# A change to a kernel

A Trainium2 kernel in raw Bass. Each change is traced through the code before it is run; then its result is given, and at the end why.

## The inputs

The reference program's inputs, by name, type and shape:

~~~text
L0_attn_hidden_states: float32 [16, 256, 128]
L0_attn_Wq: float32 [128, 128]
L0_attn_bq: float32 [128]
L0_attn_Wk: float32 [128, 128]
L0_attn_bk: float32 [128]
L0_attn_Wv: float32 [128, 128]
L0_attn_bv: float32 [128]
L0_attn_Wfq: float32 [128, 128]
L0_attn_bfq: float32 [128]
L0_attn_Wfk: float32 [128, 128]
L0_attn_bfk: float32 [128]
L0_ffn_norm_scale: float32 [128]
L0_ffn_gate_w: float32 [32, 128]
L0_ffn_gate_b: float32 [32]
L0_ffn_w1: float32 [32, 256, 128]
L0_ffn_b1: float32 [32, 256]
L0_ffn_w2: float32 [32, 128, 128]
L0_ffn_b2: float32 [32, 128]
~~~

## The kernel

This version passes the check below. Parts that the changes do not touch are left out, as marked.

~~~python
from contextlib import ExitStack
import concourse.bass as bass
from concourse import mybir
P = 128
H = 128
NTOK = 4096
NTILE = NTOK // P
NCHUNK = 2
CT = NTILE // NCHUNK
NE = 32
TOPK = 4
PAIRS = CT * TOPK
GT = 4
EW = 3 * H
ST = -(-(CT * TOPK + NE - 1) // (2 * GT)) * 2 * GT
NG = ST // GT
GW = GT * H
SLOTS = ST * P
# ... lines 19 to 24 left out
NRG = CT // GT
# ... lines 26 to 28 left out
NGF = NCHUNK * NG
# ... lines 30 to 35 left out
STORE_LAG = 6
# ... lines 37 to 39 left out
ACT = mybir.ActivationFunctionType
F32 = mybir.dt.float32
# ... lines 42 to 47 stand in the diff
        body(k, k % 2, k // 2)
    for first, stop, run in ((lead, cut or n, body), (cut or n, n, late)):
# ... lines 50 to 58 left out
def wait_count(eng, sem, count):
    if not isinstance(count, int) or count > 0:
        eng.wait_ge(sem, count)
def build(nc, x, wq, bq, wk, bk, wvT, bv, wfqT, bfq, wfkT, bfk,
          nscale, gwT, gate_b, w12T, b1, b2, out, xs, ys):
    with ExitStack() as ctx:
        def sb(name, shape, dt=F32):
            return ctx.enter_context(nc.sbuf_tensor(name, shape, dt))
# ... lines 67 to 76 stand in the diff
        swish = sb("swish", [P, 2, GW])
        hid = sb("hid", [P, 2, GW])
        hidT = sb("hidT", [P, 2, GW])
        yrow = sb("yrow", [P, 2, GW])
# ... lines 81 to 83 left out
        before = sb("before", [P, P], BF16)
        ones = sb("ones", [P, P], BF16)
# ... lines 86 to 94 left out
        gw = sb("gw", [P, NE])
        gb_f = sb("gb_f", [96, NE])
# ... lines 97 to 103 stand in the diff
        wq_s = sb("wq_s", [P, H])
        wk_s = sb("wk_s", [P, H])
        wfq_s = sb("wfq_s", [P, H])
        wfk_s = sb("wfk_s", [P, H])
# ... lines 108 to 114 stand in the diff
        dif = sb("dif", [P, CT])
        var = sb("var", [P, CT])
        vq = sb("vq", [P, 2 * CT])
        rs = sb("rs", [P, 2 * CT])
        nshift = sb("nshift", [P, CT])
# ... lines 120 to 137 left out
        pos = sb("pos", [P, PAIRS], I32)
        pos_a = sb("pos_a", [P, PAIRS], I32)
        pos_b = sb("pos_b", [P, PAIRS], I32)
        row = sb("row", [P, NCHUNK * PAIRS], I32)
        dlog = sb("dlog", [P, PAIRS])
        elog = sb("elog", [P, PAIRS])
# ... lines 144 to 150 stand in the diff
        ssum = sb("ssum", [P, 2, 4])
        vext = sb("vext", [P, 2, 2, H + 2])
        qT = hidT[:, 1].rearrange("p (s n) -> p s n", s=2)
        kvd = sb("kvd", [P, 2, KVW])
        weightsT = [[glulin[:, 0].rearrange("p s n -> p (s n)"), glulin[:, 1].rearrange("p s n -> p (s n)")],
                    [xT[:].rearrange("p s n -> p (s n)"), hidT[:].rearrange("p s n -> p (s n)")]]
        drec = sb("drec", [P, 2, NHEAD])
# ... lines 158 to 165 stand in the diff
        SPAN = PS[0:NE, 4, 2:3]
        BASE = PS[:, 4, 4:4 + NE]
        EID = PS[0:1, 4, 64:64 + ST]
        EXPERT = PS[:, 7, 384:384 + NE]
        WTOP = [PS[:, 5, 256 + c * PAIRS:256 + (c + 1) * PAIRS] for c in range(NCHUNK)]
        KV = PS[:, 6, 0:H + 2]
        CTX = PS[:, 7, 0:2 * KVW].rearrange("p (a n) -> p a n", a=2)
        x_loaded = [sem(f"x_loaded{g}") for g in range(NRG)]
# ... lines 174 to 189 left out
        u_done = sem("u_done")
        u2_done = sem("u2_done")
# ... lines 192 to 195 left out
        b2_copied = sem("b2_copied")
        b2_done = sem("b2_done")
        b2_added = sem("b2_added")
        uT_done = sem("uT_done")
# ... lines 200 to 214 left out
        scattered = [sem(f"scattered{c}") for c in range(NCHUNK)]
        xrow_loaded = [sem(f"xrow_loaded{r}") for r in range(2)]
# ... lines 217 to 223 stand in the diff
        swish_ready = sem("swish_ready")
        hid_ready = sem("hid_ready")
        hidT_ready = sem("hidT_ready")
        yrow_ready = sem("yrow_ready")
# ... lines 228 to 250 left out
        attn_done = sem("attn_done")
        based = sem("based")
# ... lines 253 to 259 stand in the diff
        ZW = PAIRS // 2 * H
        NZ = SLOTS * H // (P * ZW)
# ... lines 262 to 264 left out
        def w1_pair(k):
            return W[:, bass.ds(k * (2 * EW), 2 * EW)].rearrange("p (e n) -> p e n", n=EW)[:, :, 0:2 * H]
        block = ctx.enter_context(nc.Block())
        @block.sync
        def _(sp):
# ... lines 270 to 273 left out
            sp.dma_start(scale_col[:], nscale).then_inc(router_loaded, 16)
            sp.dma_start(gw[:], gwT).then_inc(router_loaded, 16)
            sp.dma_start(gb_f[:], gate_b.partition_broadcast(96)).then_inc(router_loaded, 16)
            for r in range(3):
                sp.dma_start(b1_f[NE * r:NE * r + NE, :], b1).then_inc(b_loaded, 16)
            for k in range(TOPK):
                sp.dma_start(b2_s[NE * k:NE * k + NE, :], b2).then_inc(b_loaded, 16)
            sp.wait_ge(zero_ready, 1)
            for c in range(NCHUNK):
# ... lines 283 to 286 left out
                if c == 0:
# ... lines 288 to 290 left out
                    sp.dma_start(W[:], w12T).then_inc(w_loaded, 16)
                    for dst, src in ((wq_s, wq), (wk_s, wk), (wfq_s, wfqT), (wfk_s, wfkT)):
                        sp.dma_start(dst[:], src).then_inc(attn_loaded, 16)
                    sp.dma_start(qkvW[:, 2 * H:3 * H], wvT).then_inc(attn_loaded, 16)
                    sp.dma_start(bqk_s[:, 0:1], bq).then_inc(attn_loaded, 16)
                    sp.dma_start(bqk_s[:, 1:2], bk).then_inc(attn_loaded, 16)
                    for n, src in enumerate((bfq, bfk, bv)):
                        sp.dma_start(abias_f[:, n * H:(n + 1) * H], src.partition_broadcast(96)).then_inc(attn_loaded, 16)
                    sp.wait_ge(bias_ready, 2)
                    for q in range(3):
                        sp.dma_start(b1_3[q:q + 1, :].rearrange("o (e n) -> o e n", n=2 * H),
# ... lines 302 to 310 stand in the diff
                    sp.dma_start(ys_v[c][bass.ds(k, 1)].rearrange("g p n -> (g p) n"), yrow[:, r, :])\
                        .then_inc(yrow_stored[r], 16)
                lead = STORE_LAG + 2
                held = {1: (NG - 5, NG - 4), 2: (NG - 3,), 3: (NG - 2,), 4: (NG - 1,)}
                for c in range(NCHUNK):
                    if c:
                        store(c - 1, NG - STORE_LAG, (NG - STORE_LAG) % 2)
                    sp.wait_ge(scattered[c], 16 * PAIRS * (f + 1))
                    for k in range(lead):
                        load(c, k, k % 2)
                        if k >= STORE_LAG:
                            store(c, k - STORE_LAG, (k - STORE_LAG) % 2)
                        for n in held.get(k, ()) if c else ():
                            store(c - 1, n, n % 2)
                    with sp.Fori(0, (NG - lead) // 2) as i:
# ... lines 326 to 332 left out
            for c in range(NCHUNK):
                for g in range(NCG):
                    sp.wait_ge(b2_added, NCHUNK + c + 1)
                    done = PAIRS * (NCHUNK + c) + CG * TOPK * (g + 1)
                    sp.wait_ge(combined, done - TOPK if done == PAIRS * NPHASE else done)
# ... lines 338 to 341 left out
            sp.wait_ge(combined, PAIRS * NPHASE)
            sp.dma_start(out_v[NTILE // CG - 1][:, CG - 1], X[:, (NTILE - 1) * H:NTILE * H]).then_inc(out_stored, 16)
            sp.wait_ge(out_stored, 16 * (NCHUNK * NCG + 1))
        @block.gpsimd
        def _(pool):
            made = [0]
            def step(ins):
                made[0] += 1
                ins.then_inc(const_step, 1)
# ... lines 351 to 385 left out
            for q in range(NRG):
# ... lines 387 to 391 left out
                with nc.allow_low_precision(reason="sums of at most one 1, then of at most four"):
# ... lines 393 to 396 left out
                    if q < NRG - 1:
                        pool.wait_ge(mask_ready, q + 1)
                        wait_count(pool, tsum_ready, q)
                        g.tensor_tensor(halves[:], m[:, 0:2 * NE], m[:, 2 * NE:4 * NE], ALU.add).then_inc(halves_ready, 1)
                        pool.wait_ge(halves_ready, q + 1)
# ... lines 402 to 416 stand in the diff
                if 20 <= i < 32 and (i - 20) % 3 == 0:
                    pool.wait_ge(mask_ready, NRG + (i - 20) // 3 + 1)
                elif i == 31:
                    pool.wait_ge(counted, NCHUNK)
                elif i == 33:
                    pool.wait_ge(based, 2 * NCHUNK)
                elif i == 35:
# ... lines 424 to 428 left out
                elif i == 58:
                    pool.wait_ge(b2_done, 1)
                elif i == 61:
                    pool.wait_ge(b2_added, 1)
            def keep_to_attention(c, i):
                ph = NCHUNK + c
                k, part = divmod((i - 9 - 2 * c) * 355 // 100, 10)
# ... lines 436 to 439 left out
                elif i == 47 or i == 49:
                    pool.wait_ge(logits_done, ph * NRG + (i - 45) // 2)
                elif 53 <= i < 53 + 2 * NRG and i % 2:
                    pool.wait_ge(mask_ready, ph * NRG + (i - 51) // 2)
                elif i == 61:
                    pool.wait_ge(counted, ph + 1)
            def keep_to_b2(i):
                if i == 16:
                    pool.wait_ge(b2_copied, 4 * NCHUNK)
                elif i == 20 or i == 24:
# ... lines 450 to 461 stand in the diff
                        pool.wait_ge(rows_ready, GT)
                    for k in range(TOPK):
                        if c:
                            keep_to_experts(ph // NCHUNK, 0, t * TOPK + k)
                        elif ph:
                            keep_to_attention(1, t * TOPK + k)
                        else:
# ... lines 469 to 476 stand in the diff
                for r in range(2):
                    pool.wait_ge(yrow_stored[r], 16 * (NG // 2) * (ph + 1))
# ... lines 479 to 481 left out
                for t in range(CT):
                    if ph and t % CG == 0:
                        pool.wait_ge(combined, PAIRS * (ph - 1) + TOPK * (t + CG))
# ... lines 485 to 504 left out
        def _(act):
# ... lines 506 to 509 left out
            def route(ph, n):
# ... lines 511 to 522 stand in the diff
                    act.wait_ge(router_loaded, 16 * NROUTER)
                for q in range(NRG):
                    Q = ph * NRG + q
                    act.wait_ge(uT_done, Q + 1)
                    wait_count(act, logits_done, Q - 1)
# ... lines 528 to 533 stand in the diff
                    if t in SCALAR_TILES:
                        act.wait_ge(u_done, CT // 2 * ph + SCALAR_TILES.index(t) + 1)
                    else:
                        act.wait_ge(u2_done, CT // 2 * ph + VECTOR_TILES.index(t) + 1)
                    a.activation(xt, xt, ACT.Identity, scale=bscale[:, t:t + 1], bias=bshift[:, t:t + 1])\
                        .then_inc(base_done, 1)
# ... lines 540 to 617 stand in the diff
                    for j in range(4):
                        step(i * 4 + (8 + j), j % 2, i * 2 + (8 + j) // 2)
                seam()
                for k in range(NG + 3, NG + 8):
                    step(k, k % 2, k // 2)
                with act.Fori(0, (NGF - NG - 8) // 4) as i:
# ... lines 624 to 626 left out
            def attention(c, n):
# ... lines 628 to 630 left out
                def norm_rows(k, s):
                    wait_count(act, qkv_turned, k + (a0 - 1))
                    for i in range(2):
                        t = k * 2 + i
                        a.activation(arow[:, s, i * H:(i + 1) * H], X[:, bass.ds((t + c * CT) * H, H)], ACT.Identity,
                                     scale=rs[:, bass.ds(t, 1)], bias=nshift[:, bass.ds(t, 1)]).then_inc(arow_ready, 1)
                def step(k, r, m):
                    s = 1 - r
                    if live(k, -1, NB):
                        norm_rows(k + 1, s)
                    if live(k, 0, NB):
                        act.wait_ge(qkv_turned, k + (a0 + 1))
                        a.activation(aT[:, r, :], PS[:, 0, 0:2 * H], ACT.Copy).then_inc(aT_ready, 1)
                    if live(k, 2, NB):
                        act.wait_ge(qkv_turned, k + (a0 + 1))
                        wait_count(act, ctx_kv_done, k + (b0 - 2))
                        a.activation(qT[:, r, :], PS[:, 1, 0:2 * H], ACT.Copy).then_inc(qT_ready, 1)
                    if live(k, 1, NB):
                        act.wait_ge(nmax_ready, k + n0)
                        wait_count(act, ctx_kv_done, k + (b0 - 2))
                        for i in range(4):
                            a.activation(esm[:, s, i, :], PS[:, 2 + 2 * s + i // 2, (i % 2) * H:(i % 2 + 1) * H], ACT.Exp,
                                         bias=nmax[:, s, i:i + 1], accum_out=ssum[:, s, i:i + 1]).then_inc(esm_ready, 1)
                    if c == 0 and live(k, 1, NB):
                        act.wait_ge(srec_ready, k + n0)
                        for i in range(2):
                            a.activation(vext[:, s, i, 0:H], PS[:, 2 + 2 * s + i, 2 * H:3 * H], ACT.Copy,
                                         scale=vext[:, s, i, H:H + 1]).then_inc(v_copied, 1)
# ... lines 659 to 662 left out
            def shifted_w1(k, r, m):
                act.wait_ge(shift_done, k + 1)
                a.activation(w1_pair(k), TP[r].rearrange("p (e n) -> p e n", e=2), ACT.Copy).then_inc(w_ready, 1)
            sweep(act, 0, NE // 2, 0, shifted_w1)
            def add_b2(f):
                for c in range(NCHUNK):
                    act.wait_ge(b2_turned, f * NCHUNK + c + 1)
                    for i in range(2):
                        a.activation(weightsT[c][i], PS[:, 2 * i:2 * i + 2, :].rearrange("p b n -> p (b n)"), ACT.Copy)\
                            .then_inc(b2_copied, 1)
            add_b2(0)
            experts(0)
            for c in range(NCHUNK):
                attention(c, NCHUNK + 2 * c)
                route(NCHUNK + c, NCHUNK + 2 * c + 1)
# ... lines 678 to 680 left out
        def _(dve):
# ... lines 682 to 687 left out
            def stats(t, c):
                v.bn_stats(st[:, bass.ds(t * 6, 6)], X[:, bass.ds(t * H, H)]).then_inc(stats_done[c], 1)
            def normalise(c, done, n, rows):
# ... lines 691 to 702 left out
                link(v.reciprocal(rs[:], vq[:]))
                v.scalar_tensor_tensor(nshift[:], sum2[:], -0.5, rs[:, rows], ALU.mult, ALU.mult)\
                    .then_inc(norm_ready, 1)
            def route(ph, n, between=None):
                c = ph % NCHUNK
                normalise(c, 1 if ph < NCHUNK else 3, n, slice(CT, 2 * CT))
# ... lines 709 to 719 stand in the diff
                if ph == 0:
# ... lines 721 to 724 left out
                for q in range(NRG):
                    Q = ph * NRG + q
                    tiles = range(q * GT, (q + 1) * GT)
                    dve.wait_ge(logits_done, Q + 1)
# ... lines 729 to 838 left out
            class Combine:
                def __init__(self, t, r, m, c, f):
                    self.t, self.r, self.m, self.c, self.f, self.ph = t, r, m, c, f, f * NCHUNK + c
                def add(self, j):
# ... lines 843 to 847 left out
                    xt = X[:, bass.ds(t * H + self.c * CT * H, H)]
                    v.scalar_tensor_tensor(xt, YG[:, bass.ds(t * TOPK + j, 1), :].rearrange("p o h -> p (o h)"),
                                           wtop[:, bass.ds(t * TOPK + (self.c * PAIRS + j), 1)], xt,
                                           ALU.mult, ALU.add).then_inc(combined, 1)
                def stats(self):
# ... lines 853 to 859 stand in the diff
                    def add(j):
                        if adding:
                            adding.add(j)
                    add(0)
                    if live(k, 1, NGF):
                        dve.wait_ge(multiplied, k + m0)
                        wait_count(dve, swish_ready, k + (g0 - 2))
                        v.tensor_scalar(glu[:, s, :].rearrange("p (q f) -> p q f", q=GT), h1[:, 0],
                                        LIMIT, None, ALU.min).then_inc(glu_ready, 1)
                    add(1)
                    if live(k, 1, NGF):
                        wait_count(dve, hid_ready, k + (g0 - 2))
                        v.tensor_scalar(lin[:, s, :].rearrange("p (q f) -> p q f", q=GT), h1[:, 1],
                                        -LIMIT, LIMIT, ALU.max, ALU.min).then_inc(lin_ready, 1)
                    add(2)
                    if live(k, 1, NGF):
# ... lines 876 to 882 stand in the diff
                    if adding and f == 0:
                        adding.stats()
# ... lines 885 to 895 left out
                for k in range(COMB_A + 2 * CTA, NGF + 1):
                    step(k, k % 2)
# ... lines 898 to 903 stand in the diff
                if ph == NPHASE - 1:
                    pairs[-1:] = [(stop - 2,), (stop - 1,)]
                for tiles in pairs:
                    t0, n = tiles[0], len(tiles)
                    ending = ph == NPHASE - 1 and t0 == CT - 1
                    for t in tiles:
                        dve.wait_ge(gathered[t % 2], 16 * (TOPK * ((ph * CT + t) // 2 + 1) - ending))
                    if t0 > first:
                        dve.wait_ge(combined, PAIRS * ph + TOPK * (t0 - 2))
                    for k in range(TOPK):
                        for t in tiles:
                            if k:
                                dve.wait_ge(combined, PAIRS * ph + TOPK * t0 + n * (k - 1) + t - t0 + 1)
# ... lines 917 to 919 left out
                            part = PS[:, bank, t % GT * H:(t % GT + 1) * H]
                            w = c * PAIRS + t * TOPK + k
                            v.scalar_tensor_tensor(part if k < TOPK - 1 else xt, YG[:, t * TOPK + k, :], wtop[:, w:w + 1],
                                                   part if k else xt, ALU.mult, ALU.add).then_inc(combined, 1)
                    if ph < NCHUNK:
                        for t in (t0, t0 + 1):
                            dve.wait_ge(combined, PAIRS * ph + TOPK * (t0 + 2) - 2 + t % 2 + 1)
# ... lines 927 to 1013 left out
            def add_b2(f):
# ... lines 1015 to 1026 left out
                for c in range(NCHUNK):
# ... lines 1028 to 1030 left out
                    v.tensor_tensor(xc, xc, PS[:, b:b + 4, :].rearrange("p b n -> p (b n)"), ALU.add).then_inc(b2_added, 1)
# ... lines 1032 to 1050 left out
        def _(pe):
            te = nc.tensor
            def turn(dst, src, n):
                for q in range(n):
                    last = te.transpose(dst[:, q * P:(q + 1) * P], src[:, q * H:(q + 1) * H], ident[:])
                return last
            def route(ph):
                c = ph % NCHUNK
                def turned(q):
# ... lines 1060 to 1067 stand in the diff
                    for i in range(GT):
                        te.matmul(LOG[q % 2][:, i * NE:(i + 1) * NE], tT[:, q % 2, i * P:(i + 1) * P], gw[:],
# ... lines 1070 to 1072 left out
                    te.matmul(LOG[q % 2].rearrange("p (t e) -> p t e", e=NE), parts_on[:],
                              gb_p[:].rearrange("p (o e) -> p o e", o=1).broadcast_to([96, GT, NE]), start=False, stop=True)\
                        .then_inc(logits_done, 1)
                def rank(q):
                    pe.wait_ge(mask_ready, ph * NRG + q + 1)
# ... lines 1078 to 1081 left out
                    if q == NRG - 1:
                        for i in range(GT):
                            last = te.matmul(CNT, own[i], ones[:, 0:1], start=False, stop=(i == GT - 1))
                        last.then_inc(counted, 1)
# ... lines 1086 to 1091 left out
                    if q < NRG - 1:
                        pe.wait_ge(tsum_ready, ph * (NRG - 1) + q + 1)
# ... lines 1094 to 1113 left out
                te.matmul(EID, ones[0:NE, 0:1], ended[:], start=True, stop=True).then_inc(eid_done, 1)
            def experts(f):
                g0 = f * NGF
                def experts_of(g):
                    _, es = nc.values_load_multi_w_load_instructions(
# ... lines 1119 to 1132 stand in the diff
                    wait_count(pe, glu_ready, n + (g0 - 1))
                    wait_count(pe, lin_ready, n + (g0 - 1))
                    for q in range(GT):
                        h1 = H1[r][:, q * 2 * H:(q + 1) * 2 * H]
# ... lines 1137 to 1196 stand in the diff
                def step(k, r, m):
                    s = 1 - r
                    if live(k, 1, NB):
                        pe.wait_ge(aT_ready, k + n0)
                        wait_count(pe, v_copied, (k + (n0 - 2)) * 2)
                        for i in range(2):
                            o = PS[:, 2 + 2 * s + i, 0:3 * H]
                            te.matmul(o, parts_on[:], abias_p[:], start=True, stop=False)
                            te.matmul(o, aT[:, s, i * P:(i + 1) * P], qkvW[:], start=False, stop=True)
                    if live(k, 0, NB):
                        pe.wait_ge(arow_ready, (k + (n0 + 1)) * 2)
                        wait_count(pe, aT_ready, k + n0)
                        last = turn(PS[:, 0, :], arow[:, r, :], 2)
                        if not live(k, 2, NB):
                            last.then_inc(qkv_turned, 1)
                    if live(k, 2, NB):
                        pe.wait_ge(esm_ready, (k + (n0 - 1)) * 4)
                        wait_count(pe, qT_ready, k + (n0 - 2))
                        for i in range(2):
                            last = te.transpose(PS[:, 1, i * P:(i + 1) * P], esm[:, r, 2 * i, :], ident[:])
                        last.then_inc(qkv_turned, 1)
                    if live(k, 3, NB):
                        pe.wait_ge(kvd_ready, (k + (n0 - 2)) * 2)
                        pe.wait_ge(qT_ready, k + (n0 - 2))
                        wait_count(pe, attn_done, k + (n0 - 3))
                        for i in range(2):
                            last = te.matmul(CTX[:, i, :], qT[:, s, i * P:(i + 1) * P], kvd[:, s, :],
                                             start=True, stop=True)
                        if not live(k, 2, NB):
                            last.then_inc(ctx_kv_done, 1)
                    if live(k, 2, NB):
                        pe.wait_ge(v_copied, (k + (n0 - 1)) * 2)
                        wait_count(pe, kvd_ready, (k + (n0 - 2)) * 2)
                        for i in range(2):
                            last = te.matmul(KV, esm[:, r, 2 * i + 1, :], vext[:, r, i, :], start=(i == 0), stop=(i == 1))
                        last.then_inc(ctx_kv_done, 1)
# ... lines 1233 to 1242 left out
            for n, wf in enumerate((wfq_s, wfk_s)):
                last = te.matmul(PS[0:96, 7, n * H:(n + 1) * H], bqk_s[:, n:n + 1].broadcast_to([P, 96]), wf[:],
                                 start=True, stop=True)
            last.then_inc(fold_done, 1)
            def add_b2(f):
                for c in range(NCHUNK):
# ... lines 1249 to 1251 left out
                    for b in range(NRG):
                        last = turn(PS[:, b, :], place[:, b * GW:(b + 1) * GW], GT)
                    last.then_inc(b2_turned, 1)
                for c in range(NCHUNK):
                    for i in range(2):
                        pe.wait_ge(b2_copied, 2 * (f * NCHUNK + c) + i + 1)
                        for t in range(CT // 2):
                            last = te.matmul(PS[:, (0 if c else 4) + 2 * i + t // GT, t % GT * H:(t % GT + 1) * H],
                                             weightsT[c][i][:, t * P:(t + 1) * P], b2_s[:], start=True, stop=True)
                    last.then_inc(b2_done, 1)
# ... lines 1262 to 1277 left out
            for f in range(2):
                pe.wait_ge(route_done, (f + 1) * NCHUNK)
                pe.wait_ge(rows_ready, CT * (f + 1) * NCHUNK)
# ... lines 1281 to 1287 stand in the diff
                    pe.wait_ge(bias_ready, 3)
                    for c in range(NCHUNK):
# ... lines 1290 to 1294 left out
def kernel(L0_attn_hidden_states, L0_attn_Wq, L0_attn_bq, L0_attn_Wk, L0_attn_bk, L0_attn_Wv, L0_attn_bv,
# ... lines 1296 to 1306 left out
    laid = [
# ... lines 1308 to 1312 left out
        ("w12T", np.concatenate([w1.transpose(3, 0, 2, 1).reshape(H, NE, 2 * H), arr["w2"].transpose(2, 0, 1)],
                                axis=2).reshape(H, NE * EW)),
# ... lines 1315 to 1323 left out
    xs = [nc.dram_tensor(f"xs{c}", (SLOTS, H), F32, kind="Internal").ap() for c in range(NCHUNK)]
# ... lines 1325 to 1328 left out
~~~

## The check

Each version is built for the chip and then run in the instruction-level simulator with its race detector on. The run must end, and the outputs must be finite and agree with the reference within bounds. A version can fail by a data race, a semaphore race, a deadlock, NaN or inf, wrong values, a read of memory that it has not written, or a refusal by the build. The simulator fills memory that was never written with NaN and refuses most reads of bytes that still belong to an earlier tile. The race detector takes semaphore waits and drains, with what follows from them, as order. Queue order serves between TensorE's matmuls and transposes, except in the row-tile case below; on another engine it does not order a compute instruction's write after an earlier compute instruction's read, whatever the distance. It also counts as data races, when nothing orders them, two engines on one PSUM bank and 32-partition quadrant, reads included; two matmuls from different row tiles of one tiling mode into one bank and quadrant; and two Pool instructions in which different Q7 cores both read or both write the same 16 partitions, the cores being counted from each operand's start partition. A wait on an engine's compute instruction covers its earlier compute instructions. Most reads of SBUF or PSUM bytes last written under another tensor's name are refused, padding included.

## Change 1, to the kernel above

~~~diff
--- before.py
+++ after.py
@@ -42,6 +42,7 @@
 BF16 = mybir.dt.bfloat16
 I32 = mybir.dt.int32
 U32 = mybir.dt.uint32
+U16 = mybir.dt.uint16
 X_AXIS = mybir.AxisListType.X
 def sweep(eng, lead, n, tail, body, cut=None, late=None, steps=2):
     for k in range(lead):
@@ -67,10 +68,11 @@
         def sem(name):
             return ctx.enter_context(nc.semaphore(name))
         X = sb("X", [P, NTILE * H])
-        U = sb("U", [P, NTILE * H])
+        U = sb("U", [P, CT * H])
+        planes = sb("planes", [P, NTILE * 2 * H], U16)
         W = sb("W", [P, NE * EW])
         YG = sb("YG", [P, PAIRS, H])
-        xrow = sb("xrow", [P, 2, GW])
+        xP = sb("xP", [P, 2, 2 * GW], U16)
         xT = sb("xT", [P, 2, GW])
         glulin = sb("glulin", [P, 2, 2, GW])
         glu, lin = glulin[:, 0], glulin[:, 1]
@@ -97,7 +99,7 @@
         gb_r = sb("gb_r", [96, NE])
         gb_p = sb("gb_p", [96, NE], BF16)
         b1_f = sb("b1_f", [96, 2 * H])
-        b1_r = sb("b1_r", [96, 2 * H])
+        b1_r = swish[0:96, 0, 0:2 * H]
         b1_p = sb("b1_p", [96, 2 * H], BF16)
         b1_3 = sb("b1_3", [3, NE * 2 * H], BF16)
         b2_s = sb("b2_s", [P, H])
@@ -108,7 +110,7 @@
         bqk_s = sb("bqk_s", [P, 2])
         qkvW = sb("qkvW", [P, 3 * H])
         abias_f = sb("abias_f", [96, 3 * H])
-        abias_r = sb("abias_r", [96, 3 * H])
+        abias_r = swish[0:96, 1, 0:3 * H]
         abias_p = sb("abias_p", [96, 3 * H], BF16)
         st = sb("st", [P, NTILE * 6])
         sum2 = sb("sum2", [P, CT])
@@ -144,7 +146,7 @@
         esum = sb("esum", [P, CT])
         erec = sb("erec", [P, CT])
         wtop = sb("wtop", [P, NCHUNK * PAIRS])
-        arow = sb("arow", [P, 2, 2 * H])
+        arow = glu
         aT = hidT[:, 0].rearrange("p (s n) -> p s n", s=2)
         nmax = sb("nmax", [P, 2, 4])
         esm = swish[:].rearrange("p s (a h) -> p s a h", a=4)
@@ -158,8 +160,8 @@
         PS = ctx.enter_context(nc.psum_tensor("PS", [P, 8, 512], F32))
         TP = [PS[:, 0, :], PS[:, 1, :]]
         H1 = [PS[:, 2:4, :].rearrange("p a n -> p (a n)"), PS[:, 4:6, :].rearrange("p a n -> p (a n)")]
-        HT = PS[:, 6, :]
-        YP = PS[:, 7, :]
+        HT = [PS[:, 0, :], PS[:, 6, :]]
+        YP = [PS[:, 7, :], PS[:, 1, :]]
         LOG = [PS[:, 2, 0:GT * NE], PS[:, 5, 0:GT * NE]]
         RANK = PS[:, 3, :]
         CNT = PS[0:NE, 4, 0:1]
@@ -217,7 +219,8 @@
         turned = sem("turned")
         xT_ready = sem("xT_ready")
         multiplied = sem("multiplied")
-        seam_turned = sem("seam_turned")
+        lifted = sem("lifted")
+        planes_ready = sem("planes_ready")
         seam_multiplied = sem("seam_multiplied")
         glu_ready = sem("glu_ready")
         lin_ready = sem("lin_ready")
@@ -253,7 +256,7 @@
         out_stored = sem("out_stored")
         x_v = x.rearrange("(c t p) h -> c p t h", c=NCHUNK, p=P)
         out_v = out.rearrange("(g t p) h -> g p t h", t=CG, p=P)
-        xs_v = [a.rearrange("(g p q) h -> g p (q h)", p=P, q=GT) for a in xs]
+        xs_v = [a.bitcast(U16).rearrange("(g r) n -> g r n", r=GW) for a in xs]
         ys_v = [a.rearrange("(g p q) h -> g p (q h)", p=P, q=GT) for a in ys]
         ZN = 8 * H
         zero = YG[:, 0:8, :].rearrange("p (o a) h -> p o (a h)", o=1)
@@ -302,9 +305,9 @@
                                      b1_p[NE * q:NE * q + NE, :]).then_inc(b1_spread, 16)
             def experts(f):
                 def load(c, k, r):
-                    t0 = f * (NGF + 3) + c * NG
-                    wait_count(sp, turned, k + (t0 - 4 if c == 0 and isinstance(k, int) and k < 2 else t0 - 1))
-                    sp.dma_start(xrow[:, r, :], xs_v[c][bass.ds(k, 1)].rearrange("g p n -> (g p) n"))\
+                    wait_count(sp, xT_ready, k + (f * NGF + c * NG - 1))
+                    sp.dma_start_transpose(xP[:, r, :].rearrange("p (w n) -> p w n", w=2),
+                                           xs_v[c][bass.ds(k, 1)].rearrange("g r n -> (g r) n"))\
                         .then_inc(xrow_loaded[r], 16)
                 def store(c, k, r):
                     sp.wait_ge(yrow_ready, k + (f * NGF + c * NG + 1))
@@ -402,15 +405,17 @@
                         g.tensor_tensor(tsum[:, q * NE:(q + 1) * NE], halves[:, 0:NE], halves[:, NE:2 * NE], ALU.add)\
                             .then_inc(tsum_ready, 1)
             def keep_to_experts(f, c, i):
-                k, part = divmod((36 * i + (2750 if c else -100)) // 10, 10)
+                k, part = divmod((36 * i + (2380 if c else -100)) // 10, 10)
                 if k < 1:
                     return
                 if part >= 7 and k < NGF:
                     pool.wait_ge(xT_ready, f * NGF + k + 1)
                 elif part >= 5 and k >= 3:
                     pool.wait_ge(hidT_ready, f * NGF + k - 2)
+                elif part >= 2 and k >= 3:
+                    pool.wait_ge(turned, f * NGF + k - 2)
                 elif part >= 2:
-                    pool.wait_ge(turned, f * (NGF + 3) + k + 1)
+                    pool.wait_ge(xT_ready, f * NGF + k)
                 elif k > 1:
                     pool.wait_ge(multiplied, f * (NGF + 4) + k - 1)
             def keep_to_front(i):
@@ -450,12 +455,12 @@
                     pool.wait_ge(b2_done, NCHUNK + (i - 16) // 4)
             def scatter(ph):
                 c = ph % NCHUNK
-                pool.wait_ge(u_done, CT // 2 * (ph + 1))
-                pool.wait_ge(u2_done, CT // 2 * (ph + 1))
                 pool.wait_ge(rows_ready, CT * ph + (GT if ph else 1))
                 if ph < NCHUNK:
                     pool.wait_ge(filled[c], 16 * NZ)
                 for t in range(CT):
+                    if t % GT == 0:
+                        pool.wait_ge(planes_ready, NRG * ph + t // GT + 1)
                     if t and t % GT == 0:
                         pool.wait_ge(rows_ready, CT * ph + t + GT)
                     elif ph == 0 and t == 1:
@@ -469,8 +474,8 @@
                             keep_to_front(t * TOPK + k)
                         i = c * PAIRS + t * TOPK + k
                         pool.indirect_dma_start(
-                            out=xs[c], out_offset=bass.IndirectOffsetOnAxis(ap=row[:, i:i + 1], axis=0),
-                            in_=U[:, (c * CT + t) * H:(c * CT + t + 1) * H], in_offset=None,
+                            out=xs[c].bitcast(U16), out_offset=bass.IndirectOffsetOnAxis(ap=row[:, i:i + 1], axis=0),
+                            in_=planes[:, (c * CT + t) * 2 * H:(c * CT + t + 1) * 2 * H], in_offset=None,
                         ).then_inc(scattered[c], 16)
             def gather(ph):
                 c = ph % NCHUNK
@@ -511,12 +516,12 @@
                 c = ph % NCHUNK
                 normalise(n)
                 act.wait_ge(norm_ready, n + 1)
-                if ph >= NCHUNK:
-                    act.wait_ge(scattered[c], 16 * PAIRS * (ph // NCHUNK))
+                wait_count(act, uT_done, NRG * ph)
+                wait_count(act, planes_ready, NRG * ph)
                 def rows(first, stop):
                     for t in SCALAR_TILES[first:stop]:
                         i = (c * CT + t) * H
-                        a.activation(U[:, i:i + H], X[:, i:i + H], ACT.Identity, scale=rs[:, CT + t:CT + t + 1],
+                        a.activation(U[:, t * H:(t + 1) * H], X[:, i:i + H], ACT.Identity, scale=rs[:, CT + t:CT + t + 1],
                                      bias=nshift[:, t:t + 1]).then_inc(u_done, 1)
                 rows(0, GT)
                 if ph == 0:
@@ -528,6 +533,18 @@
                     a.activation(tT[:, q % 2, :], TP[q % 2], ACT.Copy, scale=scale_col[:, 0:1]).then_inc(tT_done, 1)
                     if q == 0:
                         rows(GT, CT // 2)
+                if ph >= NCHUNK:
+                    act.wait_ge(scattered[c], 16 * PAIRS * (ph // NCHUNK))
+                for q in range(NRG):
+                    Q, i = ph * NRG + q, (c * CT + q * GT) * 2 * H
+                    act.wait_ge(u_done, CT // 2 * ph + (q + 1) * (GT // 2))
+                    act.wait_ge(u2_done, CT // 2 * ph + (q + 1) * (GT // 2))
+                    wait_count(act, planes_ready, Q - 1)
+                    a.activation(hid[:, q % 2, :], U[:, q * GW:(q + 1) * GW], ACT.Copy, bias=1.0).then_inc(lifted, 1)
+                    act.wait_ge(lifted, Q + 1)
+                    a.activation(planes[:, i:i + 2 * GW].rearrange("p (t w h) -> p t w h", w=2, h=H),
+                                 hid[:, q % 2, :].bitcast(U16).rearrange("p (t h w) -> p t w h", w=2, h=H), ACT.Copy)\
+                        .then_inc(planes_ready, 1)
                 act.wait_ge(res_ready, ph + 1)
                 for t in range(CT):
                     xt = X[:, (c * CT + t) * H:(c * CT + t + 1) * H]
@@ -540,78 +557,72 @@
                 act.wait_ge(dlog_ready, ph + 1)
                 a.activation(elog[:], dlog[:], ACT.Exp).then_inc(elog_ready, 1)
             def experts(f):
-                g0, t0, m0 = f * NGF, f * (NGF + 3), f * (NGF + 4)
-                def copy_y(n, r, m, bank):
+                g0, m0 = f * NGF, f * (NGF + 4)
+                def copy_y(n, r, m):
                     wait_count(act, yrow_stored[r], (m + (g0 // 2)) * 16)
-                    a.activation(yrow[:, r, :], bank, ACT.Copy).then_inc(yrow_ready, 1)
+                    a.activation(yrow[:, r, :], YP[r], ACT.Copy).then_inc(yrow_ready, 1)
                 def swish_of(n, r):
                     act.wait_ge(glu_ready, n + (g0 + 1))
                     wait_count(act, hid_ready, n + (g0 - 1))
                     a.activation(swish[:, r, :], glu[:, r, :], ACT.Gelu_apprx_sigmoid).then_inc(swish_ready, 1)
                 def copy_hid(n, r):
-                    a.activation(hidT[:, r, :], HT, ACT.Copy).then_inc(hidT_ready, 1)
-                def copy_rows(n, r):
-                    act.wait_ge(turned, n + (t0 + 1))
+                    act.wait_ge(turned, n + (g0 + 1))
+                    a.activation(hidT[:, r, :], HT[r], ACT.Copy).then_inc(hidT_ready, 1)
+                def join_rows(n, r, m):
+                    act.wait_ge(xrow_loaded[r], (m + (g0 // 2 + 1)) * 16)
                     wait_count(act, multiplied, n + (m0 - 1))
-                    a.activation(xT[:, r, :], TP[r], ACT.Copy, bias=1.0).then_inc(xT_ready, 1)
+                    a.activation(xT[:, r, :].bitcast(U16).rearrange("p (q n w) -> p q n w", q=GT, w=2),
+                                 xP[:, r, :].rearrange("p (w n q) -> p q n w", q=GT, w=2), ACT.Copy).then_inc(xT_ready, 1)
                 def step(k, r, m):
                     s = 1 - r
                     if live(k, 5, NGF) and not (isinstance(k, int) and NG + 3 <= k <= NG + 4):
                         act.wait_ge(multiplied, k + (m0 - 1))
-                        copy_y(k - 5, s, m - (3 if r == 0 else 2), YP)
+                        copy_y(k - 5, s, m - (3 if r == 0 else 2))
                     if live(k, 2, NGF):
                         swish_of(k - 2, r)
                     if live(k, 3, NGF):
-                        act.wait_ge(turned, k + (t0 + 1))
                         wait_count(act, multiplied, k + (m0 - 1))
                         copy_hid(k - 3, s)
-                    copy_rows(k, r)
+                    join_rows(k, r, m)
                 def seam():
                     k, m = NG, NG // 2
-                    z, y = 3 * f, 4 * f
+                    y = 4 * f
                     act.wait_ge(multiplied, k + (m0 - 1))
-                    copy_y(k - 5, 1, m - 3, YP)
+                    copy_y(k - 5, 1, m - 3)
                     swish_of(k - 2, 0)
-                    act.wait_ge(seam_turned, z + 1)
-                    act.wait_ge(multiplied, k + (m0 - 1))
                     copy_hid(k - 3, 1)
                     act.wait_ge(seam_multiplied, y + 1)
-                    copy_y(k - 4, 0, m - 2, YP)
+                    copy_y(k - 4, 0, m - 2)
                     swish_of(k - 1, 1)
+                    copy_hid(k - 2, 0)
                     act.wait_ge(seam_multiplied, y + 2)
-                    copy_y(k - 3, 1, m - 2, YP)
-                    act.wait_ge(seam_turned, z + 2)
-                    copy_hid(k - 2, 0)
-                    copy_rows(k, 0)
-                    copy_rows(k + 1, 1)
+                    copy_y(k - 3, 1, m - 2)
+                    copy_hid(k - 1, 1)
                     act.wait_ge(seam_multiplied, y + 3)
-                    copy_y(k - 2, 0, m - 1, YP)
-                    act.wait_ge(seam_turned, z + 3)
-                    copy_hid(k - 1, 1)
+                    copy_y(k - 2, 0, m - 1)
                     act.wait_ge(seam_multiplied, y + 4)
-                    copy_y(k - 1, 1, m - 1, YP)
+                    copy_y(k - 1, 1, m - 1)
+                    join_rows(k, 0, m)
+                    join_rows(k + 1, 1, m)
                     swish_of(k, 0)
-                    copy_rows(k + 2, 0)
+                    join_rows(k + 2, 0, m + 1)
                 def end():
                     n, m = NGF, NGF // 2
                     act.wait_ge(multiplied, n + (m0 - 1))
-                    copy_y(n - 5, 1, m - 3, YP)
+                    copy_y(n - 5, 1, m - 3)
                     swish_of(n - 2, 0)
-                    act.wait_ge(turned, n + (t0 + 1))
                     copy_hid(n - 3, 1)
                     swish_of(n - 1, 1)
                     act.wait_ge(multiplied, n + (m0 + 1))
-                    copy_y(n - 4, 0, m - 2, YP)
-                    act.wait_ge(turned, n + (t0 + 2))
+                    copy_y(n - 4, 0, m - 2)
                     copy_hid(n - 2, 0)
                     act.wait_ge(multiplied, n + (m0 + 2))
-                    copy_y(n - 3, 1, m - 2, TP[1])
-                    act.wait_ge(turned, n + (t0 + 3))
+                    copy_y(n - 3, 1, m - 2)
                     copy_hid(n - 1, 1)
                     act.wait_ge(multiplied, n + (m0 + 3))
-                    copy_y(n - 2, 0, m - 1, YP)
+                    copy_y(n - 2, 0, m - 1)
                     act.wait_ge(multiplied, n + (m0 + 4))
-                    copy_y(n - 1, 1, m - 1, H1[0][:, 0:GW])
+                    copy_y(n - 1, 1, m - 1)
                 for k in range(8):
                     step(k, k % 2, k // 2)
                 with act.Fori(0, (NG - 8) // 4) as i:
@@ -709,11 +720,11 @@
                 link(v.tensor_scalar(bscale[:], rs[:, 0:CT], 0.5, 1.0, ALU.mult, ALU.add))
                 v.scalar_tensor_tensor(bshift[:], sum2[:], -0.25, rs[:, 0:CT], ALU.mult, ALU.mult).then_inc(res_ready, 1)
                 dve.wait_ge(norm_ready, n + 1)
-                if ph >= NCHUNK:
-                    dve.wait_ge(scattered[c], 16 * PAIRS * (ph // NCHUNK))
+                wait_count(dve, uT_done, NRG * ph)
+                wait_count(dve, planes_ready, NRG * ph)
                 for t in VECTOR_TILES:
                     i = (c * CT + t) * H
-                    v.tensor_scalar(U[:, i:i + H], X[:, i:i + H], rs[:, CT + t:CT + t + 1], nshift[:, t:t + 1],
+                    v.tensor_scalar(U[:, t * H:(t + 1) * H], X[:, i:i + H], rs[:, CT + t:CT + t + 1], nshift[:, t:t + 1],
                                     ALU.mult, ALU.add).then_inc(u2_done, 1)
                 if between:
                     between()
@@ -853,7 +864,7 @@
                     dve.wait_ge(combined, self.t * TOPK + (PAIRS * self.ph + TOPK))
                     stats(self.t + self.c * CT, self.c)
             def experts(f):
-                g0, t0, m0 = f * NGF, f * (NGF + 3), f * (NGF + 4)
+                g0, m0 = f * NGF, f * (NGF + 4)
                 def step(k, r, adding=None):
                     s = 1 - r
                     h1 = H1[s].rearrange("p (q g f) -> p g q f", q=GT, g=2)
@@ -876,7 +887,7 @@
                         dve.wait_ge(swish_ready, k + g0)
                         dve.wait_ge(lin_ready, k + g0)
                         if live(k, 3, NGF):
-                            dve.wait_ge(turned, k + (t0 + 1))
+                            dve.wait_ge(turned, k + (g0 - 2))
                         v.scalar_tensor_tensor(hid[:, s, :], lin[:, s, :], 1.0, swish[:, s, :], ALU.add, ALU.mult)\
                             .then_inc(hid_ready, 1)
                     add(3)
@@ -898,6 +909,8 @@
             def combine(ph, first, stop):
                 c = ph % NCHUNK
                 bank = 6 if c else 0
+                if c == 0:
+                    dve.wait_ge(hidT_ready, (ph // NCHUNK + 1) * NGF - 1)
                 if ph != NCHUNK:
                     dve.wait_ge(b2_added, ph // NCHUNK * NCHUNK + NCHUNK)
                 pairs = [(t0, t0 + 1) for t0 in range(first, stop, 2)]
@@ -1060,8 +1073,7 @@
                     pe.wait_ge(u_done, CT // 2 * ph + (q + 1) * (GT // 2))
                     pe.wait_ge(u2_done, CT // 2 * ph + (q + 1) * (GT // 2))
                     wait_count(pe, tT_done, ph * NRG + q - 1)
-                    t0 = (c * CT + q * GT) * H
-                    turn(TP[q % 2], U[:, t0:t0 + GW], GT).then_inc(uT_done, 1)
+                    turn(TP[q % 2], U[:, q * GW:(q + 1) * GW], GT).then_inc(uT_done, 1)
                 def scores(q):
                     pe.wait_ge(tT_done, ph * NRG + q + 1)
                     wait_count(pe, topi_done, (ph * NRG + q - 1) * GT)
@@ -1119,14 +1131,10 @@
                         eid[0:1, bass.ds(g * GT, GT)], engines=[te.engine], min_val=0, max_val=(NE - 1) * EW,
                         skip_runtime_bounds_check_because="the router cuts them to NE - 1 times EW")
                     return es
-                def turn_rows(n, r, m):
-                    pe.wait_ge(xrow_loaded[r], (m + (g0 // 2 + 1)) * 16)
-                    wait_count(pe, xT_ready, n + (g0 - 1))
-                    return turn(TP[r], xrow[:, r, :], GT)
                 def turn_hid(n, r):
                     pe.wait_ge(hid_ready, n + (g0 + 1))
-                    wait_count(pe, hidT_ready, n + g0)
-                    return turn(HT, hid[:, r, :], GT)
+                    wait_count(pe, hidT_ready, n + (g0 - 1))
+                    turn(HT[r], hid[:, r, :], GT).then_inc(turned, 1)
                 def first_product(n, r):
                     es = experts_of(n)
                     pe.wait_ge(xT_ready, n + (g0 + 1))
@@ -1137,60 +1145,55 @@
                         last = te.matmul(h1, xT[:, r, q * P:(q + 1) * P], W[:, bass.ds(es[q], 2 * H)],
                                          start=True, stop=True)
                     return last
-                def second_product(n, r, bank, copied):
+                def second_product(n, r):
                     es = experts_of(n)
                     pe.wait_ge(hidT_ready, n + (g0 + 1))
-                    wait_count(pe, yrow_ready, copied + g0)
+                    wait_count(pe, yrow_ready, n + (g0 - 1))
                     for q in range(GT):
-                        last = te.matmul(bank[:, q * H:(q + 1) * H], hidT[:, r, q * P:(q + 1) * P],
+                        last = te.matmul(YP[r][:, q * H:(q + 1) * H], hidT[:, r, q * P:(q + 1) * P],
                                          W[:, bass.ds(es[q] + 2 * H, H)], start=True, stop=True)
                     return last
-                def step(k, r, m):
-                    last = turn_rows(k, r, m)
+                def step(k, r):
                     if live(k, 3, NGF):
-                        last = turn_hid(k - 3, 1 - r)
-                    last.then_inc(turned, 1)
+                        turn_hid(k - 3, 1 - r)
                     if live(k, 1, NGF):
                         last = first_product(k - 1, 1 - r)
                         if live(k, 4, NGF) and not (isinstance(k, int) and k == NG + 3):
-                            last = second_product(k - 4, r, YP, k - 4)
+                            last = second_product(k - 4, r)
                         last.then_inc(multiplied, 1)
                 def seam():
                     k = NG
-                    turn_hid(k - 3, 1).then_inc(seam_turned, 1)
+                    turn_hid(k - 3, 1)
                     first_product(k - 1, 1).then_inc(multiplied, 1)
-                    second_product(k - 4, 0, YP, k - 4).then_inc(seam_multiplied, 1)
-                    turn_rows(k, 0, k // 2).then_inc(turned, 1)
-                    second_product(k - 3, 1, YP, k - 3).then_inc(seam_multiplied, 1)
-                    turn_hid(k - 2, 0).then_inc(seam_turned, 1)
-                    turn_rows(k + 1, 1, k // 2).then_inc(turned, 1)
-                    second_product(k - 2, 0, YP, k - 2).then_inc(seam_multiplied, 1)
-                    turn_hid(k - 1, 1).then_inc(seam_turned, 1)
+                    second_product(k - 4, 0).then_inc(seam_multiplied, 1)
+                    turn_hid(k - 2, 0)
+                    second_product(k - 3, 1).then_inc(seam_multiplied, 1)
+                    turn_hid(k - 1, 1)
+                    second_product(k - 2, 0).then_inc(seam_multiplied, 1)
+                    second_product(k - 1, 1).then_inc(seam_multiplied, 1)
                     first_product(k, 0).then_inc(multiplied, 1)
-                    second_product(k - 1, 1, YP, k - 1).then_inc(seam_multiplied, 1)
-                    turn_rows(k + 2, 0, k // 2 + 1).then_inc(turned, 1)
                     first_product(k + 1, 1).then_inc(multiplied, 1)
                 def end():
                     n = NGF
-                    turn_hid(n - 3, 1).then_inc(turned, 1)
+                    turn_hid(n - 3, 1)
                     first_product(n - 1, 1).then_inc(multiplied, 1)
-                    second_product(n - 4, 0, YP, n - 4).then_inc(multiplied, 1)
-                    turn_hid(n - 2, 0).then_inc(turned, 1)
-                    second_product(n - 3, 1, TP[1], n - 4).then_inc(multiplied, 1)
-                    turn_hid(n - 1, 1).then_inc(turned, 1)
-                    second_product(n - 2, 0, YP, n - 3).then_inc(multiplied, 1)
-                    second_product(n - 1, 1, H1[0][:, 0:GW], n - 3).then_inc(multiplied, 1)
+                    second_product(n - 4, 0).then_inc(multiplied, 1)
+                    turn_hid(n - 2, 0)
+                    second_product(n - 3, 1).then_inc(multiplied, 1)
+                    turn_hid(n - 1, 1)
+                    second_product(n - 2, 0).then_inc(multiplied, 1)
+                    second_product(n - 1, 1).then_inc(multiplied, 1)
                 for k in range(8):
-                    step(k, k % 2, k // 2)
+                    step(k, k % 2)
                 with pe.Fori(0, (NG - 8) // 8) as i:
                     for j in range(8):
-                        step(i * 8 + (8 + j), j % 2, i * 4 + (8 + j) // 2)
+                        step(i * 8 + (8 + j), j % 2)
                 seam()
                 for k in range(NG + 3, NG + 8):
-                    step(k, k % 2, k // 2)
+                    step(k, k % 2)
                 with pe.Fori(0, (NGF - NG - 8) // 8) as i:
                     for j in range(8):
-                        step(i * 8 + (NG + 8 + j), j % 2, i * 4 + (NG + 8 + j) // 2)
+                        step(i * 8 + (NG + 8 + j), j % 2)
                 end()
             def attention(c):
                 n0 = c * NB
@@ -1281,7 +1284,7 @@
                 if f == 0:
                     pe.wait_ge(b2_added, NCHUNK)
                 for i in range(NIDLE_E[f]):
-                    te.matmul(YP, ones[:], ones[:, 0:1].broadcast_to([P, GW]), start=True, stop=True)
+                    te.matmul(YP[0], ones[:], ones[:, 0:1].broadcast_to([P, GW]), start=True, stop=True)
                 experts(f)
                 pe.wait_ge(yrow_ready, (f + 1) * NGF)
                 if f == 0:
~~~

### Trace

1. The diff in order.
- U16 is added. U shrinks to CT*H and planes [P, 8192] U16 is added; xrow becomes xP [P, 2, 1024] U16.
- b1_r and abias_r become views of swish; arow becomes glu.
- HT becomes banks 0 and 6, and YP banks 7 and 1. seam_turned goes; lifted and planes_ready arrive.
- xs_v becomes a U16 view of 512 rows by 256. The load waits on xT_ready and transposes by DMA.
- Pool paces on new counts; scatter waits planes_ready and sends planes.
- ACT route writes U, then hid, then planes. ACT experts joins planes into xT and has a reordered seam and a changed end.
- DVE: U indices and the waits before those writes, the turned wait, and one hidT_ready wait in combine.
- PE: turn_rows is gone; the seam is reordered and the end changed. The idle matmul targets YP[0].

2. Sizes: CT=16, PAIRS=64, ST=12*8=96, NG=24, NGF=48, NRG=4. SBUF growth: U −8192, planes +16384, b1_r −1024, abias_r −1536, arow −2048, so +3584 bytes; xP equals xrow at 4096. The total cannot be formed from the printed lines.

3. Do the planes carry the right bits? ACT writes `hid = U + 1.0`, then reads it as (t h w) and writes (t w h): 16-bit integers pass exactly through fp32. The transpose gives partition h, plane w, column = row in the group. Row p*4+q is read back by `"p (w n q) -> p q n w"`, and xT takes (q n w). Halves and slots agree. The +1 moved from copy_rows to the lift. The Trainium skill (DMA page) asks for HWDGE, a 2-byte dtype and an SBUF destination in a transpose; SP and xP meet that, 512 rows is a multiple of 16, and only SP transposes.

4. Can U be overwritten while still read? ACT and DVE both wait uT_done ≥ 4*ph and planes_ready ≥ 4*ph before phase ph's writes. Those cover PE's turns and ACT's lifts. In ph=1, DVE needs planes_ready 4, which needs u_done and u2_done of phase 0, already issued, and ACT's earlier waits of phase 0, which rest on nothing of ph=1. It ends without a cycle.

5. Is hid reused safely in the lift? Lift Q waits planes_ready ≥ Q−1, so the read in Q−2 of the same slot is complete. The planes write for ph ≥ 2 waits `scattered[c]` at 16*64*(ph//2). Scatter waits planes_ready NRG*ph + t//4 + 1 before each group. Closed.

6. arow on glu: norm_rows after experts(0) follows ACT's own wait on turned for tile 47, which goes back through hid_ready and swish_ready to the last glu read. That settles the overwrite.

7. PSUM in the steady state: turn_hid(n) waits hidT_ready ≥ n−1, so copy n−2 has left HT[r]. second_product(n) waits yrow_ready ≥ n−1, so copy n−2 has left YP[r]. hidT[r] for n=k−3 is written after multiplied ≥ k−1, which includes second_product(k−5). Banks 0, 6, 7 and 1 are distinct from H1's 2 to 5.

8. Counts: turned rises once per tile, 48 per f. multiplied rises 47 times before end and 5 times in end, giving 52 = NGF+4. The four seam products use seam_multiplied, y=4f. All agree.

9. SP in the steady state: load n waits xT_ready ≥ n−1, meaning join n−2. Load 8 needs join 6, and then store 2 needs yrow_ready 3. ACT copies y of 2 in step 7, before join 7. No loop here. After chunk 0's loads, stores up to 17 are issued. Odd ones are 1,3,…,17: nine.

10. SP at the chunk boundary, f=0, c=1: store 18 comes first, then the scattered[1] wait. k=0: load waits xT_ready ≥ 23. k=1: ≥ 24, met by join 23 in step 23. After that load, `held[1]` issues stores 19 and 20. Odd stores now number ten, so yrow_stored[1] can reach 160. k=2: load waits xT_ready ≥ 2+24−1 = 25, which is join 24. Only after this load does `held[2]` issue store 21.

11. When does ACT issue join 24? In `seam()`: copy_y 19, swish 22, copy_hid 21, copy_y 20, swish 23, copy_hid 22, copy_y 21, copy_hid 23, copy_y 22, then `copy_y(k - 1, 1, m - 1)`, and only then `join_rows(k, 0, m)`.
- copy_y 21: r=1, m=10, needs 160: ten odd stores, met by store 19.
- copy_y 22: r=0, m=11, needs 176: even stores 0 to 20 are eleven, met by store 20.
- copy_y 23: r=1, m=11, needs 176 on yrow_stored[1]: odd stores 1 to 21. Store 21 is the eleventh.

12. Is there another way to 176 or to 25? yrow_stored is raised in SP's `store`, and the eleventh odd increment is store 21, behind load(1,2) on the same queue. xT_ready reaches 25 only through join 24, behind copy_y 23 on ACT. So SP waits for ACT's join 24, ACT waits for SP's store 21. The old load waited on `turned` ≥ 25, which PE gave with turn_rows(24) in its seam before second_product(k−3), and the old copy_rows(24) stood before copy_y 22; that broke the loop. Both parts have changed, while `held` has not. The cycle is closed and independent of timing.

13. Remaining places. PE at that point waits in first_product(24) for xT_ready 25, so it cannot help. DVE's `turned` wait k−2 at step k is turn k−3, the right one for hid slot s. combine's hidT_ready wait 47 protects bank 0 from tile 46's HT read. keep_to_experts only adds Pool waits. Bias views on swish are read in lines left out.

14. Weighing: data layout, slot reuse and bank order hold in the printed lines. The seam in the first expert pass stops on every schedule: SP at xT_ready 25 with 24 reached, ACT at yrow_stored[1] 176 with 160 reached. The forecast is a deadlock.

Verdict before the run: it deadlocks (chance of passing: 4 in 100).

### Result

The version failed with a data race.

~~~text
RaceCondition: Single-core race (core 0)
WRITE(xT) without proper synchronization with prior op READ(xT) which is PE instruction #233, but this WRITE is only synchronized with PE instructions through #232.
Prior Instruction I-6304 :  PE Matmult wait:S[b2_copied]>=3 out=[dt.float32@PS_set:[[4096, 128], [1, 128]]] in=[dt.float32@b2_s_set:[[128, 128], [1, 128]], dt.float32@xT_set:[[1024, 128], [1, 128]]] start_tensor_calc=True stop_tensor_calc=True tile_size=(128, 128) tile_position=(0, 0) 
Current Instruction I-2696 : ACT Activation wait:S[xrow_loaded0]>=16 out=[dt.uint16@xT_set:[[2048, 128], [1, 1024]]] in=[dt.uint16@xP_set:[[2048, 128], [1, 4], [4, 128], [512, 2]], 0, 1, 0] func=ActivationFunctionType.Copy  update:S[xT_ready]++1
~~~

## Trying a fix

The message: ACT's I-2696, the first `join_rows`, writes `xT`, ordered only through PE instruction #232, while #233 (I-6304, after `b2_copied>=3`) reads it. That read is `weightsT[1][0]`, a view of `xT`, in `add_b2`. The old `copy_rows` waited on `turned`, raised by PE after those matmuls; `join_rows(0)` waits only on `xrow_loaded0` >= 16, since its `multiplied` count is -1. ACT must therefore wait for both `b2_done` increments of the pass. The head of ACT's `experts(f)` serves both passes; in pass 1 the `multiplied` count 51 precedes that pass's products too. First writes to the other views in `weightsT` follow `turned` or `multiplied`. Behind this race stands the loop of trace steps 10 to 12; joins 24 and 25 must precede `copy_y(k - 3, 1, m - 2)`, as the old row copies nearly did.

~~~diff
--- before.py
+++ after.py
@@ -559,4 +559,5 @@
             def experts(f):
                 g0, m0 = f * NGF, f * (NGF + 4)
+                act.wait_ge(b2_done, (f + 1) * NCHUNK)
                 def copy_y(n, r, m):
                     wait_count(act, yrow_stored[r], (m + (g0 // 2)) * 16)
@@ -597,4 +598,6 @@
                     copy_hid(k - 2, 0)
                     act.wait_ge(seam_multiplied, y + 2)
+                    join_rows(k, 0, m)
+                    join_rows(k + 1, 1, m)
                     copy_y(k - 3, 1, m - 2)
                     copy_hid(k - 1, 1)
@@ -603,6 +606,4 @@
                     act.wait_ge(seam_multiplied, y + 4)
                     copy_y(k - 1, 1, m - 1)
-                    join_rows(k, 0, m)
-                    join_rows(k + 1, 1, m)
                     swish_of(k, 0)
                     join_rows(k + 2, 0, m + 1)
~~~

`b2_done` reaches 2 and then 4 once PE has read `xT`, so the first join is ordered. Joins 24 and 25 need loads 24 and 25, which SP issues before stores 19 and 20, and `multiplied` 24, which PE gives early in its seam. Then load 26 and store 21 follow, giving `copy_y` 23 its 176. The remaining risk is a fault in left-out lines, such as bias views on `swish` or the place of `combine`; passing is likelier than not. Chance of passing: 72 in 100.

The patched version deadlocked.

~~~text
DeadlockException: Deadlock detected!
simulate(): machine quiescent with 5 timeline(s) still parked — deadlock:
  Core 0: ACT waits for PE, PE waits for ACT.
  The program has branches, so an instruction said to be still to come may never run.
  Core 0: ACT is stuck at I-3493 (EventSemaphore, just before kernel.py:575): b2_done (Sem129) is 2 and must be >= 4. PE I-12390 (Matmult, kernel.py:1263) would add 1, but comes 900 instructions after I-9638, where PE is stuck; 1 more instruction would add to it.
  Core 0: PE is stuck at I-9638 (EventSemaphore, just before kernel.py:1146): xT_ready (Sem152) is 48 and must be >= 49. ACT I-3494 (Activation, kernel.py:575) would add 1, but comes 1 instruction after I-3493, where ACT is stuck; 23 more instructions would add to it.
[cut]
~~~

### A second try, on top of the first

The race is gone, but the first patch fell short: its count for the second pass was wrong. ACT stops at `b2_done` >= 4 with 2 reached, before the first join of pass 1. PE raises the next increment 900 instructions after the `first_product` in which it waits for `xT_ready` >= 49, that is, for that join. So PE's `b2` products of pass 1 follow its experts, and `(f + 1) * NCHUNK` closes a loop. The only `b2` reads of `xT` ahead of either pass of experts are those of `add_b2(0)`, counted by `b2_done` = `NCHUNK`. In pass 1 the reads by the first products of tiles 46 and 47 are already covered by the `multiplied` counts 51 and 52. A repair can ask for `NCHUNK` in both passes.

~~~diff
--- before.py
+++ after.py
@@ -559,5 +559,5 @@
             def experts(f):
                 g0, m0 = f * NGF, f * (NGF + 4)
-                act.wait_ge(b2_done, (f + 1) * NCHUNK)
+                act.wait_ge(b2_done, NCHUNK)
                 def copy_y(n, r, m):
                     wait_count(act, yrow_stored[r], (m + (g0 // 2)) * 16)
~~~

In pass 0 PE makes both increments before its experts, and the run got past that point. In pass 1 the wait is already met, so ACT reaches its join and PE its product. The first pass, seam included, has run with the moved joins, and the seam of pass 1 has the same counts shifted. What is left is the end of pass 1 and the late `b2` add, which rest partly on left-out lines. Chance of passing: 84 in 100.

The patched version passed the check.

The run confirms the wait and the moved joins together, not on a chip; no run tested the moved joins alone. The `b2_done` wait cures the race: the first join has to follow the `b2` products that read `xT`, and the wait also covers those that read `hidT`. The first try's "both `b2_done` increments of the pass" is false for pass 1, whose products follow its experts; that was a guess at left-out lines. Its "joins 24 and 25 must precede `copy_y(k - 3, 1, m - 2)`" is too strict: the loop asks only that join 24 come before `copy_y` 23, since `copy_y` 21 and 22 need only stores 19 and 20, which SP issues before load 26. The seam could also be mended in `held`, with store 21 before load 26.

## Why change 1 failed

The deciding rule is the check's: only semaphore waits and drains, with what follows from them, order one engine's write after another's read. Before the change the order came through PE's `turn_rows(0)`, which PE issued after `add_b2(0)`, since a wait on an engine's compute instruction covers its earlier compute instructions.

The Trainium skill's architecture overview calls unsynchronised access by two engines to one memory a real hazard, so a chip could read token rows as router weights (not run).

The trace in hindsight. No step visited the first `join_rows`. Step 7 took `hidT` only in the steady state and did not ask when `xT` may be overwritten. Step 12 named the old `turned` wait of SP's load, for the seam alone, and no step asked what ACT's `turned` wait in `copy_rows` had guarded. The printed alias in `weightsT`, PE's `add_b2` and the skipped wait at n=0 show the open pair.

Steps 10 to 12 recount correctly. This deadlock is likely real but was not run: the race in the first tile stopped the first run, and both later versions already had the joins of tiles 24 and 25 moved. The patched version does not have it. Step 14 ranked this later fault first, and its statement that slot reuse holds in the printed lines is false for the first write of `xT`.

To carry over. When a change removes a cross-engine wait or the instructions behind it, list every alias of the buffer that the wait guarded, and check the first trip, where `wait_count` emits nothing, against the reads of the preceding phase. Before giving the new wait a count for each pass, check that none of the increments it counts depends on what the waiting engine does after the wait.
